# A change to a kernel

A Trainium2 kernel in raw Bass. Each change is traced through the code before it is run; then its result is given, and at the end why.

## The inputs

The reference program's inputs, by name, type and shape:

~~~text
L0_attn_x: float32 [8, 512, 128]
L0_attn_ln_w: float32 [128]
L0_attn_ln_b: float32 [128]
L0_attn_in_proj_w: float32 [128, 512]
L0_attn_conv_w: float32 [256, 4]
L0_attn_conv_b: float32 [256]
L0_attn_x_proj_w: float32 [256, 40]
L0_attn_dt_proj_w: float32 [8, 256]
L0_attn_dt_proj_b: float32 [256]
L0_attn_A_log: float32 [256, 16]
L0_attn_D_param: float32 [256]
L0_attn_out_proj_w: float32 [256, 128]
L0_attn_res_scale: float32 [1]
L0_ffn_router_w: float32 [128, 14]
L0_ffn_rms_w: float32 [14, 128]
L0_ffn_w1: float32 [14, 128, 256]
L0_ffn_w2: float32 [14, 256, 128]
L0_ffn_rms_w_s: float32 [2, 128]
L0_ffn_w1_s: float32 [2, 128, 256]
L0_ffn_w2_s: float32 [2, 256, 128]
L1_attn_w_q: float32 [128, 64]
L1_attn_w_k: float32 [128, 64]
L1_attn_w_v1: float32 [128, 64]
L1_attn_w_v2: float32 [64, 128]
L1_ffn_ln_scale: float32 [128]
L1_ffn_ln_bias: float32 [128]
L1_ffn_gate_w: float32 [8, 128]
L1_ffn_Wg: float32 [8, 128, 256]
L1_ffn_Wu: float32 [8, 128, 256]
L1_ffn_Wd: float32 [8, 256, 128]
L1_ffn_sWg: float32 [128, 256]
L1_ffn_sWu: float32 [128, 256]
L1_ffn_sWd: float32 [256, 128]
~~~

## The kernel

This version passes the check below. Parts that the changes do not touch are left out, as marked.

~~~python
import concourse.bass as bass
from concourse import mybir
from contextlib import ExitStack
def mamba_moe_attention_moe_kernel(nc: bass.Bass, A: dict, out: bass.AP):
    f32 = mybir.dt.float32
    bf16 = mybir.dt.bfloat16
    f32r = mybir.dt.float32r
    i32 = mybir.dt.int32
    ALU = mybir.AluOpType
    ACT = mybir.ActivationFunctionType
    AX = mybir.AxisListType
    P = 128
    NB, L, D = A["L0_attn_x"].shape
    TPB = L // P
    NT = NB * TPB
    NTOK = NB * L
    DI = A["L0_attn_D_param"].shape[0]
    NG = DI // P
    TAPS = A["L0_attn_conv_w"].shape[1]
    PAD = TAPS - 1
    NS = A["L0_attn_A_log"].shape[1]
# ... lines 22 to 26 left out
    HID = A["L0_ffn_w1"].shape[2]
# ... lines 28 to 33 left out
    TOPK1_EPS = 1e-5
    NEG = -1e30
    R = 512
    CAP = NTOK
    EXPERTS = (E0, E1)
# ... lines 39 to 45 stand in the diff
            return ctx.enter_context(nc.sbuf_tensor(name, shape, dt))
        def sem(name):
            return ctx.enter_context(nc.semaphore(name))
        x = sb("x", [P, NT, D])
        xT = sb("xT", [P, NB, PAD + L])
        with ExitStack() as during_blocks:
            wb_hi = during_blocks.enter_context(nc.sbuf_tensor("wb_hi", [P, 4, 3 * HID], f32r))
            wb_lo = during_blocks.enter_context(nc.sbuf_tensor("wb_lo", [P, 4, 3 * HID], f32r))
        big3 = sb("big3", [P, NG, NTOK])
        xm = big3
        ident = sb("ident", [P, P])
        cmask = sb("cmask", [P, P], bf16)
        identb = sb("identb", [P, P], bf16)
        eps = sb("eps", [P, 1])
        bT = sb("bT", [P, 2, TPB, NS])
        Wk = sb("Wk", [P, TAPS, DI])
        inw = sb("inw", [P, 2 * DI])
        xpw = sb("xpw", [P, NG, BC + RANK])
        dtw = sb("dtw", [RANK, DI])
# ... lines 65 to 70 stand in the diff
        sm = sb("sm", [P, 20, NT])
# ... lines 72 to 75 left out
        cum = sb("cum", [P, E0], bf16)
# ... lines 77 to 82 stand in the diff
        wr = sb("wr", [P, E0])
# ... lines 84 to 91 left out
        with ExitStack() as early:
            dt = early.enter_context(nc.sbuf_tensor("softplus_dt", [P, NG, NTOK], f32))
            arena = early.enter_context(nc.sbuf_tensor("arena", [P, 40, L], f32))
            sel = early.enter_context(nc.sbuf_tensor("sel", [NS, NS, P], f32))
        ring = arena[:, 16:36, :]
        XW = NB * (PAD + L)
        with ExitStack() as before_dt:
            c_hi = before_dt.enter_context(nc.sbuf_tensor("conv_hi", [P, XW + TAPS * DI], f32r))
            c_lo = before_dt.enter_context(nc.sbuf_tensor("conv_lo", [P, XW + TAPS * DI], f32r))
        hx = sb("hx", [P, NT, XR])
        hrow, row_id, row_best = hx[:, :, 0:D], hx[:, :, D], hx[:, :, D + 1]
        late = sb("late", [P, 768])
        w_raw = sb("w_raw", [P, 4, 3 * HID])
        ws_raw = sb("ws_raw", [P, 4 * HID])
        ws_hi = sb("ws_hi", [P, 4 * HID], f32r)
# ... lines 107 to 113 stand in the diff
        x_hi = sb("x_hi", [P, 2, L], f32r)
        x_lo = sb("x_lo", [P, 2, L], f32r)
# ... lines 116 to 118 left out
        hv = sb("hv", [P, 2, L])
# ... lines 120 to 126 stand in the diff
        SPAN = (2, 1)
        GTS = [n * TPB for n in SPAN]
        NGRS = [NB // n for n in SPAN]
        SCRATCH, FIELD2, FIELD3, MASKS, BELOW = slice(0, 2), 2, 3, slice(4, 6), 6
        ps = [ctx.enter_context(nc.psum_tensor(f"ps{i}", [P, 2, L], f32)) for i in range(4)]
        lnw, lnb = cols[:, 0:1], cols[:, 1:2]
        convb = cols[:, 2:2 + NG]
        dtb = cols[:, 4:4 + NG]
        Dp = cols[:, 6:6 + NG]
        lnsb = cols[:, 8:10]
        rs = rs_sb[:, :]
        xT_hi, xT_lo = (t[:, 0:XW].rearrange("p (b t) -> p b t", t=PAD + L) for t in (c_hi, c_lo))
        Wk_hi, Wk_lo = (t[:, XW:XW + TAPS * DI].rearrange("p (k c) -> p k c", c=DI) for t in (c_hi, c_lo))
        R0, R1 = BC, BC + RANK
        av, lt, dtr, bc_out = ring[:, 0:4, :], ring[:, 4:8, :], ring[:, 8:8 + NB, :], ring[:, 16:18, :]
        dA = [arena[:, 2 * i:2 * i + 2, :] for i in range(2)]
        dbxT = [arena[:, 4 + 2 * i:6 + 2 * i, :].rearrange("p h (q c) -> p (h q) c", c=DI) for i in range(3)]
# ... lines 144 to 149 left out
        TRB = [ps[0][:, j, :] for j in range(2)]
# ... lines 151 to 157 left out
        top1, top2, best2 = (sm[:, k, :] for k in (16, 17, 19))
        best1 = row_best
# ... lines 160 to 166 stand in the diff
        taps_in = sem("taps_in")
        shared_in = sem("shared_in")
        shared_split = sem("shared_split")
        rms_ready = sem("rms_ready")
        zeroed = sem("zeroed")
        stored = sem("stored")
        step = sem("step")
        step_act = sem("step_act")
        step_pool = sem("step_pool")
        phase_done = sem("phase_done")
# ... lines 177 to 201 stand in the diff
        W_BLK = (2 * HID, 3 * HID)
        def by_halves(t):
            return t.rearrange("p (b d) -> p b d", d=D)
        bc_d = nc.dram_tensor("bc_rows", (BC, NTOK), f32).ap()
# ... lines 206 to 218 left out
        smalls += [(vrows[0:1, :], vec("L0_attn_ln_w")), (vrows[1:2, :], vec("L0_attn_ln_b")),
# ... lines 220 to 222 left out
                   (rs, A["L0_attn_res_scale"].rearrange("(a o) -> a o", a=1).to_broadcast([P, 1])),
# ... lines 224 to 229 stand in the diff
                   (wqk[:, 0, :], A["L1_attn_w_q"]), (wqk[:, 1, :], A["L1_attn_w_k"]),
# ... lines 231 to 259 stand in the diff
                    first(b, b % 2)
                if 1 <= b <= NB:
                    second(b - 1, (b - 1) % 2)
                if b >= 2:
                    third(b - 2, b % 2)
# ... lines 265 to 275 stand in the diff
        def batch_at(k, j):
            return j if j < SHARED_FIRST[k] else j - NBLK[k]
        def job_of(k, i):
            return SHARED_FIRST[k] + i
        def start_of(k, j):
            blocks = min(max(j - SHARED_FIRST[k], 0), NBLK[k])
            return (j - blocks) * UNITS[k] + blocks * NH
# ... lines 283 to 285 left out
        def units(k):
            return start_of(k, jobs(k))
        def job_from(k, U):
            if not 0 <= U < units(k):
                return None
            j, q = unit(k, U)
            return None if q else j
        def job_until(k, U):
            if not 0 <= U < units(k):
                return None
            j = unit(k, U)[0]
            return j if start_of(k, j + 1) == U + 1 else None
        def at_least(eng, s, n):
            if n > 0:
                eng.wait_ge(s, n)
# ... lines 301 to 308 stand in the diff
        vs = [ring[:, 2 + j, :] for j in range(2)]
        pr = [ring[:, 4 + 4 * j:8 + 4 * j, :] for j in range(2)]
# ... lines 311 to 316 stand in the diff
            return 0 <= b < NB
# ... lines 318 to 321 left out
        @block.sync
# ... lines 323 to 329 stand in the diff
                sp.dma_start(x[:, w, :], x_d[:, w, :]).then_inc(x_in[h_], 16)
            for dst, src in smalls[1::2]:
                sp.dma_start(dst, src).then_inc(loaded, 16)
# ... lines 333 to 362 left out
            def experts(k):
# ... lines 364 to 366 left out
                def load_weights(i):
                    at_least(sp, s["w"], i - 3)
                    if k == 0:
                        at_least(sp, s["xl"], job_of(k, i - 4) + 1 if i >= 4 else 0)
                    e = sp.value_load(table[0:1, 0, i:i + 1], min_val=0, max_val=EXPERTS[k] - 1)
                    for c, name in enumerate(names):
                        dst = w_raw[:, i % 4, c * HID:(c + 1) * HID]
                        src = A[name][bass.ds(e, 1)]
                        if c < down:
                            sp.dma_start(dst, src.rearrange("o d h -> d (o h)")).then_inc(wt_in[i % 4], 16)
                        else:
                            sp.dma_start(by_halves(dst), src.rearrange("o (b p) d -> p (o b) d", p=P))\
                                .then_inc(wt_in[i % 4], 16)
                    if k == 0:
                        sp.dma_start(rw[:, i % 4:i % 4 + 1], A["L0_ffn_rms_w"][bass.ds(e, 1)].rearrange("o d -> d o"))\
                            .then_inc(wt_in[i % 4], 16)
                def by_tile(rows):
# ... lines 384 to 410 stand in the diff
                sp.dma_start(ws_raw[:, c * HID:(c + 1) * HID], A[name]).then_inc(shared_in, 16)
# ... lines 412 to 421 stand in the diff
        N_SMALL = 16 * len(smalls)
        @block.gpsimd
        def _(pool):
            n = [0]
            def link(ins):
                n[0] += 1
                ins.then_inc(step_pool, 1)
                pool.wait_ge(step_pool, n[0])
# ... lines 430 to 492 left out
            def split_weights(src, hi, lo, done):
                link(nc.gpsimd.tensor_copy(hi, src))
                nc.gpsimd.tensor_tensor(lo, src, hi, ALU.subtract).then_inc(done, 1)
            def send(k):
                GT = GTS[k]
                for G in range(NGRS[k]):
                    pool.wait_ge(ln[1 + 2 * k]["norm"], SPAN[k] * (G + 1))
                    pool.wait_ge(gt[k]["slot"], G + 1)
                    for t in range(G * GT, (G + 1) * GT):
                        for q in range(2):
                            pool.indirect_dma_start(
                                out=xs, out_offset=bass.IndirectOffsetOnAxis(ap=slot[:, q, t:t + 1], axis=0),
# ... lines 505 to 531 stand in the diff
            link(nc.gpsimd.iota(order[:, :], pattern=[[1, 32]], base=0, channel_multiplier=0,
                                allow_small_or_imprecise_dtypes=True))
            link(nc.gpsimd.tensor_scalar(region[:, :], order[:, 0:E0], float(CAP // P), None, ALU.mult))
            pool.sem_inc(consts, 1)
# ... lines 536 to 541 left out
            number_rows(0)
# ... lines 543 to 548 stand in the diff
            number_rows(1)
# ... lines 550 to 552 left out
        def _(act):
            n = [0]
            def link(ins):
                n[0] += 1
                ins.then_inc(step_act, 1)
                act.wait_ge(step_act, n[0])
            def evacuate(k, banks, scale=None, bias=None):
                s = ln[k]
# ... lines 561 to 567 stand in the diff
                    else:
                        high = xT_hi[:, bass.ds(b, 1), PAD:].rearrange("p o t -> p (o t)")
                        nc.scalar.activation(dst, banks[j], ACT.Identity, scale=scale, bias=bias)
                        nc.scalar.activation(high, banks[j], ACT.Identity, scale=scale,
                                             bias=bias).then_inc(s["xT"], 1)
                return one
# ... lines 574 to 587 left out
            barrier(act, 1)
# ... lines 589 to 606 stand in the diff
            link(nc.scalar.mul(Aneg[:, :, :], Aneg[:, :, :], -1.0))
            def softplus(b, j):
                act.wait_ge(pre["dtp"], b + 1)
                act.wait_ge(pre["dt"], b + 1 + 2)
# ... lines 611 to 623 stand in the diff
                nc.scalar.activation(bT[:, b % 2, :, :].rearrange("p q n -> p (q n)"), ps[3][:, 1, 0:TPB * NS], ACT.Copy)\
# ... lines 625 to 686 left out
            def moe(k):
# ... lines 688 to 722 left out
                def high_h(U):
                    act.wait_ge(s["um"], U + 1)
                    at_least(act, s["mm2"], U - 3)
                    nc.scalar.activation(h_hi[:, U % 4, :], hv[:, U % 2, :], ACT.Copy).then_inc(s["hi"], 1)
                def copy_y(j):
# ... lines 728 to 733 stand in the diff
# ... lines 734 to 736 left out
# ... lines 737 to 756 stand in the diff
# ... lines 757 to 804 left out
            for t in steps_of_attention():
# ... lines 806 to 826 left out
                if valid(t - 1):
# ... lines 828 to 838 stand in the diff
            def link(ins):
                n[0] += 1
                ins.then_inc(step, 1)
                dve.wait_ge(step, n[0])
# ... lines 843 to 922 left out
            def normalise(scale, b, j):
                s = ln[0]
                dve.wait_ge(s["tr"], b + 1)
                for q in range(TPB):
                    t = b * TPB + q
                    last = nc.vector.tensor_scalar(
                        rows0[:, j, q, :], x[:, bass.ds(t, 1), :].rearrange("p o d -> p (o d)"),
# ... lines 930 to 937 stand in the diff
                    dve.wait_ge(x_in[t // (NT // 2)], 16)
# ... lines 939 to 941 left out
            nc.vector.tensor_tensor(Wk_lo, Wk[:, :, :], Wk_hi, ALU.subtract).then_inc(pre["wk_lo"], 1)
# ... lines 943 to 946 left out
            def norm_and_residual(b, j):
                normalise(r2, b, j)
                for q in range(TPB):
                    t = b * TPB + q
                    xt = x[:, bass.ds(t, 1), :].rearrange("p o d -> p (o d)")
                    nc.vector.tensor_scalar(xt, xt, gain[:, bass.ds(t, 1)], shift[:, bass.ds(t, 1)],
                                            ALU.mult, ALU.add)
            def split(b, j):
# ... lines 955 to 963 stand in the diff
            def soft_dt(b, j):
                w = bass.ds(b * L, L)
                dve.wait_ge(pre["soft"], b + 1)
                own = lt[:, 2 * (j % 2):2 * (j % 2) + 2, :]
                for g in range(NG):
# ... lines 969 to 979 stand in the diff
# ... lines 980 to 1009 left out
                nc.vector.tensor_tensor(yT[b], yT[b], sz[b % 2], ALU.mult).then_inc(po["gated"], 1)
# ... lines 1011 to 1092 left out
            def take_counts(k):
                E = EXPERTS[k]
# ... lines 1095 to 1097 left out
            def lay_out(k):
# ... lines 1099 to 1117 left out
                nc.vector.scalar_tensor_tensor(out=table[:, 1, :], in0=own, scalar=float(CAP), in1=row,
# ... lines 1119 to 1139 stand in the diff
                    dve.wait_ge(blk_in[i % 3], 16 * (turn(k, 3, i) + 1))
# ... lines 1141 to 1143 left out
                def low_weights(i):
                    dve.wait_ge(s["wh"], i + 1)
                    nc.vector.tensor_tensor(wb_lo[:, i % 4, 0:W_BLK[k]], w_raw[:, i % 4, 0:W_BLK[k]],
# ... lines 1147 to 1153 stand in the diff
                    if i is None:
# ... lines 1155 to 1173 left out
                def token_rows(j):
                    dve.wait_ge(s["tr"], j + 1)
                    i = block_of(k, j)
                    if i is None:
                        b = batch_at(k, j)
# ... lines 1179 to 1189 stand in the diff
                            gate_h(U)
                        else:
                            low_h(U)
# ... lines 1193 to 1215 stand in the diff
                        last.then_inc(combined, 1)
            barrier(dve, 7)
# ... lines 1218 to 1249 left out
            for t in steps_of_attention():
                G = ranked(t)
# ... lines 1252 to 1273 left out
                    shifts(2, t + 3)
# ... lines 1275 to 1287 stand in the diff
                s = ln[0]
                pe.sem_inc(s["tr"], 2)
                def one(b, j):
                    pe.wait_ge(s["norm"], b + 1)
                    pe.wait_ge(s["xT"], b + 1)
                    for q in range(TPB):
                        last = nc.tensor.transpose(TRB[j][:, q * P:(q + 1) * P], rows0[:, j, q, :], ident[:, :])
                    last.then_inc(s["tr"], 1)
                return one
            def three(out_, w, hi, lo, start=True, stop=True):
                nc.tensor.matmul(out_, w[0], hi, start=start, stop=False)
                nc.tensor.matmul(out_, w[0], lo, start=False, stop=False)
                return nc.tensor.matmul(out_, w[1], hi, start=False, stop=stop)
# ... lines 1301 to 1307 left out
            barrier(pe, 1)
            pe.wait_ge(pre["wk_lo"], 1)
            def conv(b, j):
# ... lines 1311 to 1320 stand in the diff
                at_least(pe, pre["split"], b - 1)
                pe.wait_ge(pre["dtr"], b + 1)
# ... lines 1323 to 1328 left out
            pe.wait_ge(pre["xm"], NB + 2)
            pe.wait_ge(pre["dtr"], NB + 2)
            def project_dt(b, j):
# ... lines 1332 to 1344 stand in the diff
# ... lines 1345 to 1447 left out
            def count_group(k, G):
                E, GT = EXPERTS[k], GTS[k]
# ... lines 1450 to 1462 left out
            def count_all(k):
                E = EXPERTS[k]
# ... lines 1465 to 1611 left out
            for t in steps_of_attention():
                G = ranked(t)
# ... lines 1614 to 1639 left out
# ... lines 1640 to 1646 stand in the diff
# ... lines 1647 to 1664 left out
~~~

## The check

Each version is built for the chip and then run in the instruction-level simulator with its race detector on. The run must end, and the outputs must be finite and agree with the reference within bounds. A version can fail by a data race, a semaphore race, a deadlock, NaN or inf, wrong values, a read of memory that it has not written, or a refusal by the build. The simulator fills memory that was never written with NaN and refuses most reads of bytes that still belong to an earlier tile.

## Change 1, to the kernel above

~~~diff
--- before.py
+++ after.py
@@ -39,7 +39,8 @@
     NBLK = [(2 * NTOK + e * (R - 1)) // R for e in EXPERTS]
     ROWS = P * 576
     XR = D + 2
-    YROWS = 2 * 2 * NTOK
+    YSLOTS = 4
+    YROWS = 2 * NTOK
     ctx = ExitStack()
     with ctx:
         def sb(name, shape, dt=f32):
@@ -65,6 +66,7 @@
         opw = sb("opw", [P, NG, D])
         cols = sb("cols", [P, 16])
         Aneg = sb("Aneg", [P, NG, NS])
+        tap_w = sb("tap_w", [P, TAPS])
         wqk = sb("wqk", [P, 3, KD])
         wv2 = sb("wv2", [KD, D])
         stats = sb("stats", [P, NT, 6])
@@ -77,6 +79,8 @@
         region = sb("region", [P, E0], bf16)
         gate = sb("gate", [P, 2, NT])
         slot = sb("slot", [P, 2, NT], i32)
+        PLACES = 2
+        back = sb("back", [P, 2, NT], i32)
         table = sb("table", [P, 2, 32], i32)
         rw = sb("rw", [P, 4])
         zero = sb("zero", [P, 4 * XR])
@@ -107,7 +111,7 @@
         ws_lo = sb("ws_lo", [P, 4 * HID], f32r)
         x_blk = sb("x_blk", [P, 3, R // P, XR])
         dest = sb("dest", [P, 32, R // P], i32)
-        yb = sb("yb", [P, 4, R // P, D])
+        yb = sb("yb", [P, YSLOTS, R // P, D])
         order = late[:, E0 * NT:E0 * NT + 32]
         steps = late[:, E0 * NT + 32:E0 * NT + 32 + NB]
         cnt = late[:, 512:768].rearrange("p (r i) -> p r i", i=32)
@@ -120,7 +124,7 @@
         ya = sb("ya", [P, 2, L])
         tail = sb("tail", [P, 8 * NT * GW])
         yg = big3[:, :, :].rearrange("p g t -> p (g t)").rearrange("p (b t q d) -> p b t q d", t=TPB, q=2, d=D)
-        cwb = ring[:, 0:DI * TAPS // L, :].rearrange("p r t -> p (r t)").rearrange("p (c k) -> p c k", k=TAPS)
+        cwb = ring[:, 0:P * TAPS // L, :].rearrange("p r t -> p (r t)").rearrange("p (c k) -> p c k", k=TAPS)
         rows0 = ring[:, 18:20, :].rearrange("p j (q d) -> p j q d", d=D)
         xnt = ring[:, 14:16, :].rearrange("p j (q d) -> p j q d", d=D)
         gl0 = tail[:, :].rearrange("p (q t e) -> p q t e", t=NT, e=GW)
@@ -160,7 +164,6 @@
         loaded = sem("loaded")
         consts = sem("consts")
         ZERO, IDENT, MASKED, TABLES = range(1, 5)
-        carried = sem("carried")
         made_pe, made_act = sem("made_pe"), sem("made_act")
         VECS, GATES, CONST, SCALES, SIDES, PRODUCTS = range(1, 7)
         x_in = [sem(f"x_in{k}") for k in range(2)]
@@ -177,25 +180,29 @@
         def sems(prefix, names):
             return {n: sem(f"{prefix}_{n}") for n in names.split()}
         ln = [sems(f"ln{k}", "mom root " * (k > 1) + "num " * (k > 0) + "norm tr xT") for k in range(4)]
-        pre = sems("pre", "wk wk_hi wk_lo x_lo conv xm xp dtr split dtp absd soft dsum dt")
+        pre = sems("pre", "wk wk_hi wk_lo x_lo conv xm xp dtr split dtp soft dt tap taps")
         bc_sent = [sem(f"bc_sent{k}") for k in range(2)]
         bc_got = [sem(f"bc_got{k}") for k in range(2)]
         cs_in = [sem(f"cs_in{k}") for k in range(4)]
         sc = sems("sc", "u bt btc ut utc da dbt dbx bb own scan hc ns y")
         po = sems("po", "z sz gated tr gc o add")
         gt = [sems(f"gt{k}", "lt hot prefix slot cum table" + " tk rz root" * k) for k in range(2)]
-        mo = [sems(f"mo{k}", "sent xt xh xl id wh w h hi lo mm2 ye tr te " + " g sil um" * k) for k in range(2)]
+        mo = [sems(f"mo{k}", "sent xt xh xl w h hi lo mm2 ye tr te " + " g sil um id wh" * k) for k in range(2)]
         combined = sem("combined")
-        gate_in, gate_exp = sem("gate_in"), sem("gate_exp")
+        gated, weighed = sem("gated"), sem("weighed")
+        FIRST_LOGITS, SECOND_LOGITS, SECOND_GATES = range(1, 4)
         blk_in = [sem(f"blk_in{i}") for i in range(3)]
         wt_in = [sem(f"wt_in{i}") for i in range(4)]
-        y_out = [sem(f"y_out{i}") for i in range(4)]
-        got = [sem(f"got{b}") for b in range(4)]
+        y_out = [sem(f"y_out{i}") for i in range(3)]
+        y_sent = [sem(f"y_sent{i}") for i in range(YSLOTS)]
+        y_in = [sem(f"y_in{i}") for i in range(3)]
+        got = [sem(f"got{b}") for b in range(3)]
         at = sems("at", "q qe v ve s mx p pt pts o add")
         block = ctx.enter_context(nc.Block())
         x_d = A["L0_attn_x"].rearrange("b (k p) d -> p (b k) d", p=P)
         out_d = out.rearrange("b (k p) d -> p (b k) d", p=P)
         xs = nc.dram_tensor("xs", (ROWS, XR), f32).ap()
+        ys = nc.dram_tensor("ys", (NBLK[0] * R, D), f32).ap()
         yd = nc.dram_tensor("yd", (YROWS, D), f32).ap()
         W1, W2 = slice(0, HID), slice(HID, 2 * HID)
         UP, DOWN = slice(HID, 2 * HID), slice(2 * HID, 3 * HID)
@@ -224,6 +231,7 @@
                    (Aneg[:, :, :], A["L0_attn_A_log"].rearrange("(g p) n -> p g n", p=P)),
                    (opw[:, :, :], A["L0_attn_out_proj_w"].rearrange("(g p) n -> p g n", p=P)),
                    (dtw[:, :], A["L0_attn_dt_proj_w"]),
+                   (tap_w[:, :], A["L0_attn_conv_w"][P:2 * P, :]),
                    (wr[:, :], A["L0_ffn_router_w"]),
                    (gwr[:, :], A["L1_ffn_gate_w"]),
                    (rmsr[0:E0, :], A["L0_ffn_rms_w"]), (rmsr[E0:E0 + E0S, :], A["L0_ffn_rms_w_s"]),
@@ -231,29 +239,15 @@
                    (wqk[:, 2, :], A["L1_attn_w_v1"]), (wv2[:, :], A["L1_attn_w_v2"])]
         xpw_d = A["L0_attn_x_proj_w"].rearrange("(g p) n -> p g n", p=P)
         smalls += [(xpw[:, :, 0:BC], xpw_d[:, :, RANK:RANK + BC]), (xpw[:, :, BC:], xpw_d[:, :, 0:RANK])]
-        BARRIERS = (1, 3, 4, 7, 8, 11, 12)
+        BARRIERS = (1, 3, 4, 7, 8, 11)
         def ended(n):
             return 3 * (1 + BARRIERS.index(n))
         def barrier(eng, n):
             eng.drain().then_inc(phase_done, 1)
             eng.wait_ge(phase_done, ended(n))
-        def fours(eng, one):
-            with eng.Fori(0, NB // 4) as i:
-                for j in range(4):
-                    one(i * 4 + j, j)
-        def thrice_skewed(eng, first, second, third):
-            first(0, 0)
-            first(1, 1)
-            second(0, 0)
-            with eng.Fori(0, NB // 2 - 1) as i:
-                for j in range(2):
-                    b = i * 2 + j
-                    first(b + 2, j)
-                    second(b + 1, 1 - j)
-                    third(b, j)
-            second(NB - 1, 1)
-            third(NB - 2, 0)
-            third(NB - 1, 1)
+        def fours(one):
+            for b in range(NB):
+                one(b, b % 4)
         def thrice_unrolled(first, second, third):
             for b in range(NB + 2):
                 if b < NB:
@@ -265,11 +259,13 @@
         UNITS = (4, 2)
         AHEAD = (3, 2)
         LOOK = (2, 1)
-        SEND_LAG = 4
-        Y_OUT = 16 * (R // P)
+        STORE_LAG = 6
+        Y_SENT = 16 * (R // P)
+        LOADS_AHEAD = 3
         def jobs(k):
             return NB + NBLK[k]
         SHARED_FIRST = (4, 4)
+        SUMMED_WITHIN = 4
         def block_of(k, j):
             i = j - SHARED_FIRST[k]
             return i if 0 <= i < NBLK[k] else None
@@ -301,8 +297,6 @@
         def turn(k, slots, i):
             before = 0 if k == 0 else (NBLK[0] + slots - 1 - i % slots) // slots
             return before + i // slots
-        def carry(eng):
-            eng.sem_inc(carried, 1)
         sz, gy = [[ring[:, r + 2 * j:r + 2 * j + 2, :] for j in range(2)] for r in (0, 4)]
         yT = [big3[:, :, b * L:(b + 1) * L] for b in range(NB)]
         qT = [ring[:, j, :] for j in range(2)]
@@ -311,6 +305,8 @@
         pt = ring[:, 12:14, :]
         w_qk, w_v = (ring[:, 16, r * P:(r + 1) * P] for r in range(2))
         wT = [ring[0:KD, 17, r * P:(r + 1) * P] for r in range(3)]
+        def by_scalar(b):
+            return range(2) if b % 2 else range(1, 2)
         def steps_of_attention():
             return range(-3, NB + 2)
         def valid(b):
@@ -323,7 +319,7 @@
         def _(sp):
             sp.dma_start(inw[:, :], A["L0_attn_in_proj_w"]).then_inc(taps_in, 16)
             sp.dma_start(cwb[:, :, :].rearrange("p c k -> p (c k)"),
-                         A["L0_attn_conv_w"].rearrange("(a c) k -> a (c k)", a=1).to_broadcast([P, DI * TAPS]))\
+                         A["L0_attn_conv_w"][0:P, :].rearrange("(a c) k -> a (c k)", a=1).to_broadcast([P, P * TAPS]))\
                 .then_inc(taps_in, 16)
             for h_ in range(2):
                 w = slice(h_ * NT // 2, (h_ + 1) * NT // 2)
@@ -384,27 +380,49 @@
                     return rows.rearrange("(q p) d -> p q d", p=P)
                 def load_rows(i):
                     at_least(sp, s["xt"], i - 2)
-                    at_least(sp, s["id"], i - 2)
+                    if k:
+                        at_least(sp, s["id"], i - 2)
                     r = sp.value_load(table[0:1, 1, i:i + 1], min_val=0, max_val=ROWS - R)
                     sp.dma_start(x_blk[:, i % 3, :, :], by_tile(xs[bass.ds(r, R), :])).then_inc(blk_in[i % 3], 16)
+                def store_rows(i):
+                    sp.wait_ge(s["te"], job_of(k, i) + 1)
+                    sp.dma_start(by_tile(ys[i * R:(i + 1) * R, :]), yb[:, i % 3, :, :])\
+                        .then_inc(y_out[i % 3], 16)
                 def load_outputs(b):
-                    if b >= 4:
-                        sp.wait_ge(combined, k * NB + b - 3)
-                    first = (k * NB + b) * 2 * L
+                    if b >= 3:
+                        sp.wait_ge(combined, NB + b - 2)
+                    first = b * 2 * L
                     src = yd[first:first + 2 * L, :].rearrange("(p j) d -> p (j d)", p=P)
-                    sp.dma_start(yg[:, b, :, :, :].rearrange("p t q d -> p (t q d)"), src).then_inc(got[b % 4], 16)
+                    sp.dma_start(yg[:, b, :, :, :].rearrange("p t q d -> p (t q d)"), src).then_inc(y_in[b % 3], 16)
                 sp.wait_ge(gt[k]["table"], 1)
                 for i in range(4):
                     load_weights(i)
                 sp.wait_ge(s["sent"], 16 * 2 * NT)
+                if k == 0:
+                    for i in range(NBLK[0] + STORE_LAG):
+                        if i < NBLK[0]:
+                            load_rows(i)
+                            if i >= 4:
+                                load_weights(i)
+                        if i >= STORE_LAG:
+                            store_rows(i - STORE_LAG)
+                    return
                 for i in range(NBLK[k]):
                     load_rows(i)
                     if i >= 4:
                         load_weights(i)
-                for i in range(NBLK[k], NBLK[k] + 4):
-                    sp.wait_ge(y_out[i % 4], Y_OUT * turn(k, 4, i))
+                for i in range(NBLK[k], NBLK[k] + YSLOTS):
+                    sp.wait_ge(y_sent[i % YSLOTS], Y_SENT * (i // YSLOTS))
                 for b in range(NB):
                     load_outputs(b)
+                    if b >= LOADS_AHEAD:
+                        store_result(b - LOADS_AHEAD)
+                for b in range(NB - LOADS_AHEAD, NB):
+                    store_result(b)
+            def store_result(c):
+                sp.wait_ge(combined, NB + c + 1)
+                w = slice(c * TPB, (c + 1) * TPB)
+                sp.dma_start(out_d[:, w, :], x[:, w, :]).then_inc(stored, 16)
             experts(0)
             sp.wait_ge(phase_done, ended(8))
             for c, name in enumerate(("L1_ffn_sWg", "L1_ffn_sWu")):
@@ -412,10 +430,6 @@
             sp.dma_start(by_halves(ws_raw[:, DOWN]), A["L1_ffn_sWd"].rearrange("(b p) d -> p b d", p=P))\
                 .then_inc(shared_in, 16)
             experts(1)
-            for c in range(NB):
-                sp.wait_ge(combined, NB + c + 1)
-                w = slice(c * TPB, (c + 1) * TPB)
-                sp.dma_start(out_d[:, w, :], x[:, w, :]).then_inc(stored, 16)
             sp.wait_ge(stored, 16 * NB)
         SHARED_IN = (16 * 2 * E0S, 16 * 2 * E0S + 16 * 3)
         W_IN = (16 * 3, 16 * 3)
@@ -505,27 +519,40 @@
                                 in_=hx[:, t, :], in_offset=None).then_inc(mo[k]["sent"], 16)
             def number_rows(k):
                 link(nc.gpsimd.iota(row_id.rearrange("p (b t) -> p b t", t=TPB), pattern=[[2 * L, NB], [2, TPB]],
-                                    base=k * 2 * NTOK, channel_multiplier=2 * TPB,
+                                    base=0 if k else 1 << 20, channel_multiplier=2 * TPB,
                                     allow_small_or_imprecise_dtypes=True))
             def experts(k):
                 s = mo[k]
                 n_ = W_BLK[k]
-                def low_weights(i):
-                    pool.wait_ge(s["wh"], i + 1)
-                    nc.gpsimd.tensor_tensor(wb_lo[:, i % 4, 0:n_], w_raw[:, i % 4, 0:n_], wb_hi[:, i % 4, 0:n_],
-                                            ALU.subtract).then_inc(s["w"], 1)
+                if k == 0:
+                    for i in range(NBLK[0]):
+                        pool.wait_ge(wt_in[i % 4], W_IN[0] * (turn(0, 4, i) + 1))
+                        if i >= 4:
+                            pool.wait_ge(s["mm2"], start_of(0, job_of(0, i - 4) + 1))
+                        split_weights(w_raw[:, i % 4, 0:n_], wb_hi[:, i % 4, 0:n_], wb_lo[:, i % 4, 0:n_], s["w"])
+                    return
                 def send_outputs(i):
                     pool.wait_ge(s["te"], job_of(k, i) + 1)
                     for q in range(R // P):
                         pool.indirect_dma_start(
                             out=yd, out_offset=bass.IndirectOffsetOnAxis(ap=dest[:, i, q:q + 1], axis=0),
-                            in_=yb[:, i % 4, q, :], in_offset=None, bounds_check=YROWS - 1,
-                            oob_is_err=False).then_inc(y_out[i % 4], 16)
-                for i in range(NBLK[k] + SEND_LAG):
-                    if k and i < NBLK[k]:
-                        low_weights(i)
-                    if i >= SEND_LAG:
-                        send_outputs(i - SEND_LAG)
+                            in_=yb[:, i % YSLOTS, q, :], in_offset=None, bounds_check=YROWS - 1,
+                            oob_is_err=False).then_inc(y_sent[i % YSLOTS], 16)
+                for i in range(NBLK[k]):
+                    send_outputs(i)
+            def fetch():
+                pool.wait_ge(gt[0]["table"], PLACES)
+                for i in range(NBLK[0], NBLK[0] + 3):
+                    pool.wait_ge(y_out[i % 3], 16 * (i // 3))
+                for b in range(NB):
+                    if b >= 3:
+                        pool.wait_ge(combined, b - 2)
+                    for q in range(2):
+                        for t in range(TPB):
+                            pool.indirect_dma_start(
+                                out=yg[:, b, t, q, :], out_offset=None, in_=ys[0:NBLK[0] * R, :],
+                                in_offset=bass.IndirectOffsetOnAxis(ap=back[:, q, b * TPB + t:b * TPB + t + 1], axis=0))\
+                                .then_inc(got[b % 3], 16)
             pool.wait_ge(phase_done, ended(4))
             link(nc.gpsimd.iota(steps[:, :], pattern=[[R, NB]], base=0, channel_multiplier=0,
                                 allow_small_or_imprecise_dtypes=True))
@@ -543,6 +570,7 @@
             pool.wait_ge(zeroed, 16 * 2 * NB)
             send(0)
             experts(0)
+            fetch()
             pool.wait_ge(shared_in, SHARED_IN[1])
             split_weights(ws_raw[:, 0:3 * HID], ws_hi[:, 0:3 * HID], ws_lo[:, 0:3 * HID], shared_split)
             pool.wait_ge(mo[0]["sent"], 16 * 2 * NT)
@@ -561,7 +589,6 @@
                 act.sem_inc(s["xT"], 2)
                 def one(b, j):
                     act.wait_ge(s["tr"], b + 1 + 2)
-                    carry(act)
                     dst = xT[:, bass.ds(b, 1), PAD:].rearrange("p o t -> p (o t)")
                     if scale is None:
                         nc.scalar.activation(dst, banks[j], ACT.Copy).then_inc(s["xT"], 1)
@@ -589,18 +616,28 @@
             act.sem_inc(pre["xm"], 2)
             def silu_conv(b, j):
                 act.wait_ge(pre["conv"], b + 1)
-                carry(act)
-                for g in range(NG):
-                    last = nc.scalar.activation(xm[:, g, bass.ds(b * L, L)], ps[1 + j][:, g, :], ACT.Silu,
-                                                bias=convb[:, g:g + 1])
-                last.then_inc(pre["xm"], 1)
+                nc.scalar.activation(xm[:, 1, b * L:(b + 1) * L], ps[1 + j][:, 1, :], ACT.Identity,
+                                     scale=tap_w[:, PAD:PAD + 1], bias=convb[:, 1:2]).then_inc(pre["tap"], 1)
+                nc.scalar.activation(xm[:, 0, b * L:(b + 1) * L], ps[1 + j][:, 0, :], ACT.Silu, bias=convb[:, 0:1])
+            def silu_taps(b):
+                act.wait_ge(pre["taps"], b + 1)
+                w = xm[:, 1, b * L:(b + 1) * L]
+                nc.scalar.activation(w, w, ACT.Silu).then_inc(pre["xm"], 1)
             act.sem_inc(pre["dtr"], 2)
             def copy_dt(b, j):
                 act.wait_ge(pre["xp"], b + 1)
-                carry(act)
                 nc.scalar.activation(dtr[0:RANK, bass.ds(b, 1), :].rearrange("p o t -> p (o t)"), ps[3][R0:R1, j, :],
                                      ACT.Copy).then_inc(pre["dtr"], 1)
-            thrice_skewed(act, evacuate(0, TRB, lnw, lnb), silu_conv, copy_dt)
+            take_columns_of = evacuate(0, TRB, lnw, lnb)
+            for b in range(NB + 3):
+                if b < NB:
+                    take_columns_of(b, b % 2)
+                if 1 <= b <= NB:
+                    silu_conv(b - 1, (b - 1) % 2)
+                if 3 <= b:
+                    copy_dt(b - 3, (b - 3) % 2)
+                if 2 <= b <= NB + 1:
+                    silu_taps(b - 2)
             nc.scalar.preload_act_table_set("natural_log_exp_and_others")
             act.wait_ge(loaded, N_SMALL)
             link(nc.scalar.activation(Aneg[:, :, :], Aneg[:, :, :], ACT.Exp))
@@ -611,13 +648,11 @@
                 a, own = (t[:, 2 * (j % 2):2 * (j % 2) + 2, :] for t in (av, lt))
                 for g in range(NG):
                     last = nc.scalar.activation(a[:, g, :], ps[j][:, g, :], ACT.Abs, bias=dtb[:, g:g + 1])
-                last.then_inc(pre["absd"], 1)
-                act.wait_ge(pre["absd"], b * 2 + 1)
-                nc.scalar.activation(a, a, ACT.Exp, scale=-1.0).then_inc(pre["absd"], 1)
-                act.wait_ge(pre["absd"], b * 2 + 2)
+                link(last)
+                link(nc.scalar.activation(a, a, ACT.Exp, scale=-1.0))
                 nc.scalar.activation(own, a, ACT.Ln, bias=1.0)\
                     .then_inc(pre["soft"], 1)
-            fours(act, softplus)
+            fours(softplus)
             barrier(act, 3)
             def token_major_u(b):
                 act.wait_ge(sc["bt"], b + 1)
@@ -728,6 +763,12 @@
                     act.wait_ge(s["mm2"], start_of(k, j + 1))
                     at_least(act, s["tr"], j - 1)
                     nc.scalar.activation(ya[:, j % 2, :], ps[3][:, 0, :], ACT.Copy).then_inc(s["ye"], 1)
+                def output_rows(j):
+                    act.wait_ge(s["tr"], j + 1)
+                    i = block_of(k, j)
+                    at_least(act, y_sent[i % YSLOTS], Y_SENT * (i // YSLOTS))
+                    nc.scalar.activation(yb[:, i % YSLOTS, :, :].rearrange("p q d -> p (q d)"), ps[3][:, 1, :],
+                                         ACT.Copy).then_inc(s["te"], 1)
                 high_x(0)
                 for U in range(units(k) + 3):
                     if U < units(k):
@@ -737,20 +778,38 @@
                     j = job_from(k, U + LOOK[k] + 1)
                     if j is not None:
                         high_x(j)
-                    j = job_from(k, U + LOOK[k] + 2 + k)
-                    if j is not None and block_of(k, j) is not None:
+                    j = job_from(k, U + LOOK[k] + 2)
+                    if k and j is not None and block_of(k, j) is not None:
                         high_weights(block_of(k, j))
                     j = job_until(k, U - 2)
                     if j is not None:
                         copy_y(j)
+                    j = job_until(k, U - 3)
+                    if k and j is not None and block_of(k, j) is not None:
+                        output_rows(j)
+                    if k and 0 <= U - units(k) + 3 < SUMMED_WITHIN:
+                        weigh_outputs(U - units(k) + 3)
+                if k:
+                    for b in range(SUMMED_WITHIN, NB):
+                        weigh_outputs(b)
             barrier(act, 7)
             moe(0)
             barrier(act, 8)
             def weigh(k):
-                act.wait_ge(gate_in, k + 1)
+                act.wait_ge(gated, SECOND_LOGITS if k else FIRST_LOGITS)
                 nc.scalar.activation(top2, top2, ACT.Exp)
                 Z = gl0[:, BELOW, :, 0:EXPERTS[k]]
-                nc.scalar.activation(Z, Z, ACT.Exp).then_inc(gate_exp, 1)
+                nc.scalar.activation(Z, Z, ACT.Exp).then_inc(weighed, 1)
+            def weigh_outputs(b):
+                if b == 0:
+                    act.wait_ge(gated, SECOND_GATES)
+                act.wait_ge(y_in[b % 3], 16 * (b // 3 + 1))
+                for q in by_scalar(b):
+                    for i in range(TPB):
+                        t = b * TPB + i
+                        last = nc.scalar.activation(yg[:, b, i, q, :], yg[:, b, i, q, :], ACT.Copy,
+                                                    scale=gate[:, q, t:t + 1])
+                last.then_inc(weighed, 1)
             def inverse_root(out_, square, scale, done):
                 link(nc.scalar.activation(out_, square, ACT.Ln, scale=scale, bias=eps[:, 0:1]))
                 nc.scalar.activation(out_, out_, ACT.Exp, scale=-0.5).then_inc(done, 1)
@@ -828,11 +887,9 @@
                     take_columns(3, t - 1)
                 if valid(t + 2):
                     take_v(t + 2)
+            weigh(1)
             barrier(act, 11)
             moe(1)
-            barrier(act, 12)
-            nc.scalar.preload_act_table_set("natural_log_exp_and_others")
-            weigh(1)
         @block.vector
         def _(dve):
             n = [0]
@@ -930,8 +987,9 @@
                         mu[:, bass.ds(t, 1)], scale[:, bass.ds(t, 1)], ALU.subtract, ALU.mult)
                 last.then_inc(s["norm"], 1)
             dve.wait_ge(taps_in, 32)
+            nc.vector.tensor_copy(Wk[:, PAD, P:], inw[:, P:DI])
             for k in range(TAPS):
-                last = nc.vector.tensor_tensor(Wk[:, k, :], inw[:, 0:DI], cwb[:, :, k], ALU.mult)
+                last = nc.vector.tensor_tensor(Wk[:, k, 0:P], inw[:, 0:P], cwb[:, :, k], ALU.mult)
             last.then_inc(pre["wk"], 1)
             for t in range(NT):
                 if t % (NT // 2) == 0:
@@ -955,9 +1013,21 @@
                 dve.wait_ge(pre["xp"], b + 1)
                 at_least(dve, bc_sent[j], 16 * (b // 2))
                 nc.vector.tensor_copy(bc_out[0:BC, j, :], ps[3][0:BC, j, :]).then_inc(pre["split"], 1)
+            def earlier_taps(b, j):
+                dve.wait_ge(pre["tap"], b + 1)
+                for d_ in range(1, TAPS):
+                    w = xm[:, 1, b * L + d_:(b + 1) * L]
+                    last = nc.vector.scalar_tensor_tensor(out=w, in0=ps[1 + j][:, 1, 0:L - d_],
+                                                          scalar=tap_w[:, PAD - d_:PAD - d_ + 1], in1=w,
+                                                          op0=ALU.mult, op1=ALU.add)
+                    if d_ < PAD:
+                        link(last)
+                last.then_inc(pre["taps"], 1)
             for b in range(NB + 3):
                 if b < NB:
                     norm_and_residual(b, b % 2)
+                if 2 <= b <= NB + 1:
+                    earlier_taps(b - 2, b % 2)
                 if b >= 3:
                     split(b - 3, (b - 3) % 2)
             dve.sem_inc(pre["dt"], 4)
@@ -969,11 +1039,10 @@
                     last = nc.vector.scalar_tensor_tensor(out=dt[:, g, w], in0=ps[j][:, g, :],
                                                           scalar=dtb[:, g:g + 1], in1=own[:, g, :],
                                                           op0=ALU.add, op1=ALU.add)
-                last.then_inc(pre["dsum"], 1)
-                dve.wait_ge(pre["dsum"], b + 1)
+                link(last)
                 nc.vector.tensor_tensor(dt[:, :, w], dt[:, :, w], own, ALU.max)\
                     .then_inc(pre["dt"], 1)
-            fours(dve, soft_dt)
+            fours(soft_dt)
             barrier(dve, 3)
             def own_input(N):
                 b = N // NS
@@ -1119,21 +1188,37 @@
                                                op0=ALU.mult, op1=ALU.add)
                 link(nc.vector.tensor_scalar(cnt[:, 2, :], own, -1.0, float(GW), ALU.mult, ALU.add))
                 nc.vector.tensor_scalar(table[:, 0, :], own, float(E - 1), None, ALU.min).then_inc(s["table"], 1)
+                if k == 0:
+                    begin = cnt[:, 2, 0:E]
+                    link(nc.vector.tensor_tensor(begin, ends, blocks, ALU.subtract))
+                    link(nc.vector.tensor_scalar(begin, begin, float(R), None, ALU.mult))
+                    link(nc.vector.scalar_tensor_tensor(out=begin, in0=order[:, 0:E], scalar=-float(CAP), in1=begin,
+                                                        op0=ALU.mult, op1=ALU.add))
+                    moved = gl0[:, SCRATCH, :, 0:E]
+                    off = sm[:, 12:14, :]
+                    link(nc.vector.tensor_tensor(
+                        moved, gl0[:, MASKS, :, 0:E],
+                        begin.unsqueeze(1).unsqueeze(1).to_broadcast([P, 2, NT, E]), ALU.mult))
+                    link(nc.vector.tensor_reduce(off, moved, op=ALU.add, axis=AX.X))
+                    nc.vector.tensor_tensor(back[:, :, :], off, sm[:, 10:12, :], ALU.add).then_inc(s["table"], 1)
             def weigh(k, eps):
                 E, s = EXPERTS[k], gt[k]
                 Z = gl0[:, BELOW, :, 0:E]
                 if k == 0:
                     nc.vector.tensor_tensor(top2, top2, gain, ALU.mult)
                     nc.vector.tensor_tensor(Z, Z, gain.unsqueeze(2).to_broadcast([P, NT, E]), ALU.mult)\
-                        .then_inc(gate_in, 1)
-                else:
-                    dve.sem_inc(gate_in, 1)
-                dve.wait_ge(gate_exp, k + 1)
+                        .then_inc(gated, 1)
+                dve.wait_ge(weighed, k + 1)
                 link(nc.vector.tensor_reduce(t0, Z, op=ALU.add, axis=AX.X))
                 link(nc.vector.scalar_tensor_tensor(out=t0, in0=t0, scalar=eps, in1=top2, op0=ALU.mult, op1=ALU.add))
                 link(nc.vector.tensor_scalar(t0, t0, 1.0, None, ALU.add))
                 link(nc.vector.reciprocal(gate[:, 0, :], t0))
-                link(nc.vector.tensor_tensor(gate[:, 1, :], gate[:, 0, :], top2, ALU.mult))
+                last = nc.vector.tensor_tensor(gate[:, 1, :], gate[:, 0, :], top2, ALU.mult)
+                if k:
+                    last.then_inc(gated, 1)
+                    dve.wait_ge(gated, SECOND_GATES)
+                else:
+                    link(last)
             def moe(k):
                 s = mo[k]
                 def destinations(i):
@@ -1147,7 +1232,7 @@
                                             wb_hi[:, i % 4, 0:W_BLK[k]], ALU.subtract).then_inc(s["w"], 1)
                 def low_x(j):
                     i = block_of(k, j)
-                    if i is not None:
+                    if k and i is not None:
                         destinations(i)
                     dve.wait_ge(s["xh"], j + 1)
                     hi, lo = x_hi[:, j % 2, :], x_lo[:, j % 2, :]
@@ -1179,11 +1264,13 @@
                         xb = x[:, b * TPB:(b + 1) * TPB, :].rearrange("p t d -> p (t d)")
                         last = nc.vector.tensor_tensor(xb, xb, ps[3][:, 1, :], ALU.add)
                     else:
-                        at_least(dve, y_out[i % 4], Y_OUT * turn(k, 4, i))
-                        last = nc.vector.tensor_copy(yb[:, i % 4, :, :].rearrange("p q d -> p (q d)"), ps[3][:, 1, :])
+                        at_least(dve, y_out[i % 3], 16 * (i // 3))
+                        last = nc.vector.tensor_copy(yb[:, i % 3, :, :].rearrange("p q d -> p (q d)"), ps[3][:, 1, :])
                     last.then_inc(s["te"], 1)
                 low_x(0)
                 lay_out(k)
+                if k:
+                    weigh(1, TOPK1_EPS)
                 for U in range(units(k) + AHEAD[k] + 2):
                     if U < units(k):
                         if k:
@@ -1193,23 +1280,35 @@
                     if k and 1 <= U <= units(k):
                         low_h(U - 1)
                     j = job_from(k, U + LOOK[k] + 2)
-                    if k == 0 and j is not None and block_of(k, j) is not None:
+                    if k and j is not None and block_of(k, j) is not None:
                         low_weights(block_of(k, j))
                     j = job_from(k, U + LOOK[k] + 1)
                     if j is not None:
                         low_x(j)
                     j = job_until(k, U - 1 - AHEAD[k])
-                    if j is not None:
+                    if j is not None and (k == 0 or block_of(k, j) is None):
                         token_rows(j)
+                    if k and 0 <= U - units(k) + 2 < SUMMED_WITHIN:
+                        combine(1, U - units(k) + 2)
+                if k:
+                    for b in range(SUMMED_WITHIN, NB):
+                        combine(1, b)
             def combine(k, b):
-                s = mo[k]
-                dve.wait_ge(got[b % 4], 16 * (2 * k + b // 4 + 1))
+                if k == 0:
+                    dve.wait_ge(got[b % 3], 16 * 2 * TPB * (b // 3 + 1))
+                else:
+                    dve.wait_ge(y_in[b % 3], 16 * (b // 3 + 1))
+                w = slice(b * TPB, (b + 1) * TPB)
                 for q in range(2):
-                    for i in range(TPB):
-                        t = b * TPB + i
-                        last = nc.vector.scalar_tensor_tensor(out=x[:, t, :], in0=yg[:, b, i, q, :],
-                                                              scalar=gate[:, q, t:t + 1], in1=x[:, t, :],
-                                                              op0=ALU.mult, op1=ALU.add)
+                    if k and q in by_scalar(b):
+                        dve.wait_ge(weighed, 2 + b + 1)
+                        last = nc.vector.tensor_tensor(x[:, w, :], x[:, w, :], yg[:, b, :, q, :], ALU.add)
+                    else:
+                        for i in range(TPB):
+                            t = b * TPB + i
+                            last = nc.vector.scalar_tensor_tensor(out=x[:, t, :], in0=yg[:, b, i, q, :],
+                                                                  scalar=gate[:, q, t:t + 1], in1=x[:, t, :],
+                                                                  op0=ALU.mult, op1=ALU.add)
                     if q == 0:
                         link(last)
                     else:
@@ -1275,13 +1374,10 @@
                 if valid(t):
                     add_attention(t)
                     statistics(3, t)
+            dve.sem_inc(gated, 1)
             take_counts(1)
             barrier(dve, 11)
             moe(1)
-            barrier(dve, 12)
-            weigh(1, TOPK1_EPS)
-            for b in range(NB):
-                combine(1, b)
         @block.tensor
         def _(pe):
             def transposes():
@@ -1311,10 +1407,10 @@
                 pe.wait_ge(pre["x_lo"], b + 1)
                 pe.wait_ge(pre["xm"], b + 1)
                 for g in range(NG):
-                    for k in range(TAPS):
-                        xh, xl = (t[:, bass.ds(b, 1), k:k + L].rearrange("p o t -> p (o t)") for t in (xT_hi, xT_lo))
+                    for k in range(PAD * g, TAPS):
+                        xh, xl = (t[:, b, k:k + L] for t in (xT_hi, xT_lo))
                         last = three(ps[1 + j][:, g, :], [t[:, k, g * P:(g + 1) * P] for t in (Wk_hi, Wk_lo)], xh, xl,
-                                     k == 0, k == TAPS - 1)
+                                     k == PAD * g, k == TAPS - 1)
                 last.then_inc(pre["conv"], 1)
             def project_x(b, j):
                 pe.wait_ge(pre["xm"], b + 1 + 2)
@@ -1332,13 +1428,12 @@
                 pe.wait_ge(pre["dt"], b + 1)
                 if j == 3:
                     pe.wait_ge(pre["split"], NB)
-                carry(pe)
                 for g in range(NG):
                     last = nc.tensor.matmul(ps[j][:, g, :], dtw[:, g * P:(g + 1) * P],
                                             dtr[0:RANK, bass.ds(b, 1), :].rearrange("p o t -> p (o t)"),
                                             start=True, stop=True)
                 last.then_inc(pre["dtp"], 1)
-            fours(pe, project_dt)
+            fours(project_dt)
             pe.wait_ge(consts, MASKED)
             barrier(pe, 3)
             def accumulate(out_, in_, first_):
@@ -1640,7 +1735,6 @@
             barrier(pe, 11)
             pe.wait_ge(shared_split, 2)
             moe(1)
-            barrier(pe, 12)
 _IN_ORDER = ['L0_attn_x', 'L0_attn_ln_w', 'L0_attn_ln_b', 'L0_attn_in_proj_w', 'L0_attn_conv_w', 'L0_attn_conv_b',
              'L0_attn_x_proj_w', 'L0_attn_dt_proj_w', 'L0_attn_dt_proj_b', 'L0_attn_A_log', 'L0_attn_D_param',
              'L0_attn_out_proj_w', 'L0_attn_res_scale', 'L0_ffn_router_w', 'L0_ffn_rms_w', 'L0_ffn_w1', 'L0_ffn_w2',
~~~

### Trace

1. Hunks in order.
- `YSLOTS = 4`, `YROWS` halves; new SBUF `tap_w`, `back`; `cwb` halves.
- Semaphores: `carried`, `absd`, `dsum`, `gate_in`, `gate_exp` go; `tap`, `taps`, `gated`, `weighed`, `y_sent`, `y_in` come; `y_out` and `got` have 3 slots; `id`, `wh` only for k = 1.
- DRAM `ys`; `tap_w` load joins `smalls`; barrier 12 goes; `fours` unrolled.
- SP: `store_rows`, `load_outputs` on `y_in`, `store_result` interleaved.
- Pool: `number_rows` base, k = 0 weight split, `send_outputs`, `fetch`.
- ScalarE: `silu_conv`, `silu_taps`, `softplus` links, `output_rows`, `weigh_outputs`, `weigh(1)` moved.
- VectorE: `Wk`, `earlier_taps`, `back`, `weigh`, `token_rows`, `combine`.
- TensorE: `conv` does one tap for g = 1.

2. Shapes. The old wait `16 * (2 * k + b // 4 + 1)` gives NB = 8. `convb = cols[:, 2:2 + NG]` gives NG = 2. A PSUM tile `[P, 2, L]` with `R = 512` rows transposed into `ps[3][:, 1, :]` gives L = 512, TPB = 4, D = 128. So `ps[1 + j][:, 0, :]` and `ps[1 + j][:, 1, :]` are each one 2 KiB bank.

3. Is every `Wk` byte written before it is read? The new writes are `tensor_copy(Wk[:, PAD, P:], inw[:, P:DI])` and `Wk[:, k, 0:P]` for each k. Columns `P:DI` of taps 0 to PAD−1 are no longer written. The unchanged line `tensor_tensor(Wk_lo, Wk[:, :, :], Wk_hi, ALU.subtract)` reads the whole of `Wk`, and `Wk_hi` covers all `TAPS * DI` columns too. `Wk = sb("Wk", [P, TAPS, DI])` is its own tensor, and the old loop `Wk[:, k, :]` was its only printed writer. The producer of `Wk_hi` (`wk_hi`) is left out. The subtract therefore reads 3 × 128 unwritten columns per partition for TAPS = 4, on every schedule. The simulator fills these with NaN, so `Wk_lo[:, 0:PAD, P:]` becomes NaN.

4. Does that NaN reach a matmul? `for k in range(PAD * g, TAPS)` gives k = PAD only for g = 1, reading `[:, PAD, P:2P]`, which is written. For g = 0 all taps read columns `0:P`, also written. The NaN columns are never multiplied into an output. What remains is the read of unwritten memory itself, which the check lists as a failure.

5. Bank use in `ps[1 + j][:, 1, :]`. ScalarE reads it in `silu_conv` and attaches `pre["tap"]`; VectorE waits `tap >= b + 1` and reads it. ScalarE's next instruction reads `[:, 0, :]`, another bank. The Trainium skill, "PSUM — Partial Sum Buffer", states that different banks run clean. TensorE rewrites the tile for b + 2 after `pre["xm"] >= b + 3`. With the initial 2, that means `silu_taps(b)` finished, which waited on `taps >= b + 1`. VectorE's reads are thereby finished. In `earlier_taps(b - 2, b % 2)` the parity equals that of b − 2.

6. Tap arithmetic. PSUM holds u[t]; the old sum is over `w[k] * u[t + k - PAD]`. ScalarE writes `w[PAD] * u + bias`; VectorE adds `w[PAD - d_] * u[0:L - d_]` into columns `d_:L`. The indices agree, given zero padding. Successive overlapping updates are separated by `link(last)`. One tensor input is in PSUM, which is legal.

7. Can the pre-phase loop deadlock? ScalarE trip 2 runs `take(2)`, `silu_conv(1)`, `silu_taps(0)`; the last waits `taps >= 1`, given in VectorE trip 2 after `norm_and_residual(2)`, which waits `tr >= 3` (initial 2 plus transpose 0). TensorE in trip 2 runs first(2), `conv(1)` needing `xm >= 2` (initial), then `project_x(0)` needing `xm >= 3`, that is `silu_taps(0)`. `silu_conv(1)` needs only `conv(1)`, which precedes it. Trip 3: `conv(2)` needs `xm >= 3`, available. `copy_dt(0)` waits `xp >= 1`. VectorE `earlier_taps(1)` needs `tap >= 2`, from ScalarE trip 2. No cycle appears. The maker of `x_lo` is left out.

8. Is `tap_w` loaded? It increments `loaded` through `smalls`; its first read follows `barrier(act, 1)`. `convb`'s source `vrows` comes on the same semaphore, but the wait before barrier 1 is in left-out lines.

9. `y_out` for k = 0. NBLK[0] blocks; `token_rows` for block 3 waits `y_out[0] >= 16`, from `store_rows(0)`, issued at SP trip 6. `load_rows(6)` waits `xt >= 4`, and `load_weights(6)` waits `w >= 3` and `xl >= job_of(2) + 1`. With `LOOK = 2` units and 2 units per routed block, x transposes run about one job ahead of compute, so `xt >= 4` (block 3 transposed) comes before `token_rows` of block 3. TensorE's loop is left out; the printed lines show no cycle. Reuse of `y_out[0]` by store 3 follows `te`, which follows VectorE's wait on store 0, so one DMA is in flight per slot.

10. `fetch`. It waits `table >= 2` for `back` and `y_out[i % 3] >= 16 * (i // 3)` for i = NBLK..NBLK+2, the full store count per slot. `got[b % 3]` receives 8 DMAs per batch; `combine` waits 128, then 256 for b = 3, whose issue waits `combined >= 1`. Counts match. SP's wait on `table >= 1` is met by the first increment, VectorE executing in order.

11. `gated` and `weighed`. `gated`: 1 from `weigh(0)`, 2 from `dve.sem_inc`, 3 from the last gate. `weighed`: 1, 2 from `weigh`, then one per `weigh_outputs(b)`, matching `2 + b + 1`. `dve.sem_inc(gated, 1)` is a sequencer increment, which the PSUM page warns is no completion signal; ScalarE then overwrites `top2` and `Z`. Whether earlier waits cover those writers is in left-out lines, so a race here is possible, late in the run.

12. Tail of k = 1. `load_outputs(3)` waits `combined >= NB + 1`; `combine(1, 0)` stands at U = units − 2, while all `y_sent` need `output_rows` of the last block. The blocks end four shared jobs before the end, so that precedes it. `weigh_outputs(0)` scales q = 1 only while VectorE reads q = 0; the ranges are disjoint. `store_result(b - 3)` waits for `combined >= NB + b - 2`, already met.

13. For k = 0 `row_id` with base `1 << 20` gives no destination, as `destinations` is skipped. SBUF grows by under 300 bytes.

14. Forecast. The unwritten read in step 3 occurs on every schedule, at the start of the kernel, before the possible race of step 11. Its NaN stays out of the outputs by step 4, so the outcome turns on the read being reported. The printed subtract over `Wk[:, :, :]` reads bytes nothing wrote, and the version is expected to fail there as a read of unwritten memory; a NaN report on `Wk_lo` or a pass are the alternatives.

Verdict before the run: it reads memory that it has not written, or goes out of bounds (chance of passing: 30 in 100).

### Result

The version read memory that it had not written, or went out of bounds.

~~~text
RuntimeError: Attempt to read data for sbuf tensor Wk (id: 16) accessed memory that's partially uninitialized
~~~

## Trying a fix

Step 3 of the trace already found this: the message names `Wk`, and columns `P:DI` of taps 0 to `PAD - 1` have no writer. Every tap needs defined bytes there, since the subtract and likely the unprinted `Wk_hi` producer read them; shrinking only the subtract would leave that second reader.

~~~diff
--- before.py
+++ after.py
@@ -988,5 +988,6 @@
                 last.then_inc(s["norm"], 1)
             dve.wait_ge(taps_in, 32)
-            nc.vector.tensor_copy(Wk[:, PAD, P:], inw[:, P:DI])
+            for k in range(TAPS):
+                nc.vector.tensor_copy(Wk[:, k, P:], inw[:, P:DI])
             for k in range(TAPS):
                 last = nc.vector.tensor_tensor(Wk[:, k, 0:P], inw[:, 0:P], cwb[:, :, k], ALU.mult)
~~~

The copies define columns `P:DI` of all taps, the following loop defines `0:P`, and `pre["wk"]` still rises on the last VectorE write, so no semaphore count or SBUF total moves. `conv` for g = 1 still multiplies only tap `PAD`, so the filler cannot change a result. The remaining risk is a later fault that this read hid, such as the ordering around `gated` or the k = 1 tail; the printed counts agree, so a pass is likely. Chance of passing: 86 in 100.

The patched version passed the check.

The run confirms that filling columns `P:DI` for all taps removes the refusal; it was not run on a chip. The patch gives every byte a writer, but by the printed code no output depends on the filled columns, so it only quiets the check. It gives up the single-tap write, and filler still passes through the split. "would leave that second reader" rests on a guess at left-out lines, which no run tested. Another place to mend is the layout: a `Wk` without those columns needs no filler.

## Why change 1 failed

The deciding rule comes from the message and the check's own statement: most reads that cover bytes nothing has written, a read of `Wk` as here among them, are refused, whether or not the values are used later. Before the change, the loop over `Wk[:, k, :]` wrote all `DI` columns of each tap and so protected the whole-tensor readers. The message does not name the instruction, so the first reader may be the left-out producer of `Wk_hi` or the printed subtract.

By the printed code only the checker objects: `range(PAD * g, TAPS)` makes the matmuls read only written slices, so the holes never reach an output (not run on a chip).

The trace in hindsight. The forecast was right, and step 3 decided it. The last sentence of step 3 did not hold: the read of the unwritten columns was refused, so `Wk_lo[:, 0:PAD, P:]` never became NaN. The result settles the doubt left by step 14: the read itself is refused, before any NaN matters. The sizes in step 2 were inferred, and TAPS = 4 in step 3 follows from the printed shape of `L0_attn_conv_w`; the fault needs `PAD` above 0 and `DI` above `P`. Steps 7, 8, 9 and 12 rested partly on left-out lines. The patched version keeps the `dve.sem_inc(gated, 1)` of step 11, and the race detector did not report it; that pass settles nothing about the chip.

To carry over. When a change narrows the writes into a tensor without shrinking it, list every unchanged reader, especially whole-tensor reads such as `Wk[:, :, :]` in a hi/lo split, and check that each byte it covers still has a writer, even where no later matmul uses it.
